# A change to a kernel

A Trainium2 kernel in Tile for eight cores. Each change is traced through the code before it is run; then its result is given, and at the end why.

## The inputs

From the reference program:

~~~python
kernel_name = 'mk_macaron_d1_jaxref_r8_2306fb'
~~~

The reference program's inputs, by name, type and shape, before any split over the cores:

~~~text
L0_attn_x: bfloat16 [1, 1024, 256]
L0_attn_w_qkv: bfloat16 [256, 768]
L0_attn_w_g: bfloat16 [256, 256]
L0_attn_w_proj: bfloat16 [256, 256]
L0_attn_gn_weight: bfloat16 [256]
L0_attn_gn_bias: bfloat16 [256]
L0_ffn_gate_w: bfloat16 [256, 768]
L0_ffn_up_w: bfloat16 [256, 768]
L0_ffn_down_w: bfloat16 [768, 256]
L0_ffn_gate_scale: bfloat16 [768]
L0_ffn_up_scale: bfloat16 [768]
L0_ffn_down_scale: bfloat16 [256]
~~~

## The kernel

This version passes the check below.

~~~python
import ml_dtypes
import numpy as np
import concourse.bass as bass
import concourse.tile as tile
from concourse import mybir
from concourse.libnrt import PhysicalAddress, get_dma_mask_from_physical, logical_to_physical_core_id
F32 = mybir.dt.float32
BF16 = mybir.dt.bfloat16
FP16 = mybir.dt.float16
I16 = mybir.dt.int16
ACTF = mybir.ActivationFunctionType
ALU = mybir.AluOpType
AX = mybir.AxisListType
ENG = mybir.EngineType
EPS = 1e-5
GROUPS = [list(range(8))]
SENDERS = [(1, 2), (3, 4, 5), (6, 7)]
def input_shard_spec():
    return {"L0_attn_x": (None, ("core_a", "core_b", "hbm"), None)}
def _core_tables():
    C, H, D, T = 256, 16, 16, 1024
    d = np.arange(C)
    j = d // 2
    dim_scale = (2.0 * j + 0.4 * C) / (1.4 * C)
    inv_freq = 1.0 / 10000.0 ** (2.0 * j / C)
    pos = np.arange(T, dtype=np.float64)[:, None]
    scale = dim_scale[None, :] ** (pos / 512.0)
    ang = inv_freq[None, :] * pos
    gamma = 1.0 - 2.0 ** (-5.0 - (d // D))
    dec = gamma[None, :] ** pos
    sgn = np.where(d % 2 == 0, -1.0, 1.0)[None, :]
    cos, sin = np.cos(ang) * scale, np.sin(ang) * scale * sgn
    qf, kf = dec * D ** -0.5, 1.0 / dec
    tab = np.concatenate([cos * kf, sin * kf, cos * qf, sin * qf], axis=1)
    earlier = np.zeros((8, 128, 7, 128))
    for r in range(8):
        for c in range(r):
            earlier[r, :, c] = np.eye(128)
    return tab.astype(ml_dtypes.bfloat16), earlier.reshape(8 * 128, 7 * 128).astype(ml_dtypes.bfloat16)
def _consts():
    p = np.arange(128)
    causal = (p[:, None] % 64 <= np.arange(64)[None, :]).astype(np.float64)
    same = (p[:, None] // 16 == p[None, :] // 16).astype(np.float64)
    pair = (p[:, None] // 32 == p[None, :] // 32).astype(np.float64)
    blk32 = ((p[:, None] % 32) // 16 == np.arange(32)[None, :] // 16).astype(np.float64)
    rest = np.concatenate([same, same / 16.0, pair, causal, blk32], axis=1)
    return np.eye(128).astype(ml_dtypes.bfloat16), rest.astype(ml_dtypes.bfloat16)
def kernel(tc, ins, outs):
    nc = tc.nc
    pid = nc.sync.partition_id()
    tab_np, earlier_np = _core_tables()
    id_np, rest_np = _consts()
    dram = dict(
        tab=nc.inline_tensor(tab_np, name="xpos_tab"),
        earlier=nc.inline_tensor(earlier_np, name="earlier_chunks"),
        ident=nc.inline_tensor(id_np, name="ident_mat"),
        rest=nc.inline_tensor(rest_np, name="const_mats"),
    )
    with (
        tc.sbuf_pool(name="sb", bufs=1) as sb,
        tc.psum_pool(name="ps", bufs=7) as ps,
        tc.psum_pool(name="pw", bufs=1) as pw,
        tc.manual_schedule(engines={ENG.PE, ENG.Activation, ENG.DVE, ENG.Pool, ENG.SP}),
    ):
        _body(tc, nc, ins, outs, pid, dram, sb, ps, pw)
def _body(tc, nc, ins, outs, pid, dram, sb, ps, pw):
    V, A, G, P, S = nc.vector, nc.scalar, nc.gpsimd, nc.tensor, nc.sync
    out = outs[0]
    x = ins["L0_attn_x"]
    def bank(shape, dt=F32, name="bank"):
        return ps.tile(shape, dt, tag="b", name=name)
    def t(shape, dt, name):
        return sb.tile(shape, dt, name=name)
    x_sb = t([128, 256], BF16, "x_sb")
    S.dma_start(out=x_sb[:], in_=x[0])
    ident = t([128, 128], BF16, "ident")
    A.dma_start(out=ident[:], in_=dram["ident"][:, :])
    wg_r = t([128, 2, 768], BF16, "wg_r")
    wu_r = t([128, 2, 768], BF16, "wu_r")
    wd_r = t([128, 6, 256], BF16, "wd_r")
    gview = ins["L0_ffn_gate_w"][:, :].rearrange("(k p) i -> p k i", p=128)
    uview = ins["L0_ffn_up_w"][:, :].rearrange("(k p) i -> p k i", p=128)
    dview = ins["L0_ffn_down_w"][:, :].rearrange("(k p) o -> p k o", p=128)
    for h in range(2):
        s = slice(h * 384, (h + 1) * 384)
        S.dma_start(out=wg_r[:, :, s], in_=gview[:, :, s])
        S.dma_start(out=wu_r[:, :, s], in_=uview[:, :, s])
    for h in range(2):
        S.dma_start(out=wd_r[:, 3 * h:3 * h + 3, :], in_=dview[:, 3 * h:3 * h + 3, :])
    wqkv = t([128, 2, 768], BF16, "wqkv")
    qview = ins["L0_attn_w_qkv"][:, :].rearrange("(k p) i -> p k i", p=128)
    S.dma_start(out=wqkv[:, :, 512:768], in_=qview[:, :, 512:768])
    S.dma_start(out=wqkv[:, :, 0:512], in_=qview[:, :, 0:512])
    tab = t([128, 4, 256], BF16, "tab")
    S.dma_start(out=tab[:], in_=dram["tab"][bass.ds(pid * 128, 128), :].rearrange("p (a c) -> p a c", a=4))
    cst = t([128, 480], BF16, "cst")
    S.dma_start(out=cst[:], in_=dram["rest"][:, :])
    same16, blk16, pair = (cst[:, 128 * i:128 * i + 128] for i in range(3))
    causal, blk32 = cst[:, 384:448], cst[:, 448:480]
    wgt = t([128, 2, 256], BF16, "wgt")
    S.dma_start(out=wgt[:], in_=ins["L0_attn_w_g"][:, :].rearrange("(k p) i -> p k i", p=128))
    wpr = t([128, 2, 256], BF16, "wpr")
    S.dma_start(out=wpr[:], in_=ins["L0_attn_w_proj"][:, :].rearrange("(k p) i -> p k i", p=128))
    gnv = t([4, 128], BF16, "gnv")
    S.dma_start(out=gnv[0:2, :], in_=ins["L0_attn_gn_weight"][:].rearrange("(a b) -> a b", b=128))
    S.dma_start(out=gnv[2:4, :], in_=ins["L0_attn_gn_bias"][:].rearrange("(a b) -> a b", b=128))
    ds_b = t([128, 256], BF16, "ds_b")
    S.dma_start(out=ds_b[:], in_=ins["L0_ffn_down_scale"][:].unsqueeze(0).broadcast_to([128, 256]))
    mci = t([128, 7, 128], BF16, "mci")
    S.dma_start(out=mci[:], in_=dram["earlier"][bass.ds(pid * 128, 128), :].rearrange("p (c t) -> p c t", c=7))
    epst = t([128, 1], F32, "epst")
    V.memset(epst[:], EPS)
    eps2 = t([128, 1], F32, "eps2")
    V.memset(eps2[:], EPS * EPS)
    warm = t([128, 512], BF16, "warm")
    V.memset(warm[:], 0.0)
    A.preload_act_table_set("abs_reciprocal_sqrt_and_small")
    vec = t([14, 128], BF16, "vec")
    G.dma_start(out=vec[0:6, :], in_=ins["L0_ffn_gate_scale"][:].rearrange("(a b) -> a b", b=128))
    G.dma_start(out=vec[6:12, :], in_=ins["L0_ffn_up_scale"][:].rearrange("(a b) -> a b", b=128))
    G.dma_start(out=vec[12:14, :], in_=ins["L0_ffn_down_scale"][:].rearrange("(a b) -> a b", b=128))
    mhalf = t([128, 1], F32, "mhalf")
    G.memset(mhalf[:], -0.5)
    meanm = t([128, 128], BF16, "meanm")
    G.memset(meanm[:], 1.0 / 256)
    ones = t([128, 128], BF16, "ones")
    G.memset(ones[:], 1.0)
    v_eo = t([128, 544], BF16, "v_eo")
    G.memset(v_eo[:], 0.0)
    q_eo = t([128, 544], BF16, "q_eo")
    G.memset(q_eo[:], 0.0)
    allx = []
    for h, ranks in enumerate(SENDERS):
        a = t([128, len(ranks), 256], BF16, f"allx{h}")
        G.memset(a[:], 0.0)
        allx.append(a)
    wps = pw.tile([128, 512], F32, name="wps")
    def keep_warm(n, cols=512):
        for _ in range(n):
            P.matmul(wps[:, 0:cols], lhsT=warm[:, 0:128], rhs=warm[:, 0:cols], start=True, stop=True)
    def eo(tile_):
        v = tile_[:].rearrange("p (e x) -> p e x", e=2)[:, :, 0:256]
        return v.rearrange("p e (i z) -> p e i z", z=32)[:, :, :, 0:16]
    def by_parity(ap):
        return ap.rearrange("p (i e d) -> p e i d", e=2, d=16)
    Q0 = 2.0 ** -8 * (1 + 2.0 ** -13)
    BIG = 1.5 * 2.0 ** 30
    wg_q = t([128, 2, 768], FP16, "wg_q")
    wu_q = t([128, 2, 768], FP16, "wu_q")
    wd_q = t([128, 6, 256], FP16, "wd_q")
    def q1(dst, src, eng):
        if eng is A:
            A.mul(dst, src, Q0)
        elif eng is G:
            G.tensor_scalar(dst, src, Q0, 1.0, ALU.mult, ALU.mult)
        else:
            V.tensor_scalar(dst, src, Q0, None, ALU.mult)
    def q2(dst):
        hi = dst.bitcast(I16)
        V.tensor_scalar(hi, hi, BIG, BIG, ALU.add, ALU.subtract)
    h0, h1 = slice(0, 384), slice(384, 768)
    keep_warm(8)
    st1 = t([128, 6], F32, "st1")
    V.bn_stats(st1[:], x_sb[:])
    mv1 = t([128, 2], F32, "mv1")
    V.bn_aggr(mv1[:], st1[:])
    rs1 = t([128, 1], F32, "rs1")
    A.activation(rs1[:], mv1[:, 1:2], ACTF.Abs_reciprocal_sqrt, bias=epst[:])
    A.preload_act_table_set("silu_and_others")
    xc1 = t([128, 256], BF16, "xc1")
    V.tensor_scalar(xc1[:], x_sb[:], mv1[:, 0:1], None, ALU.subtract)
    xn1 = t([128, 256], BF16, "xn1")
    V.tensor_scalar(xn1[:], xc1[:], rs1[:], None, ALU.mult)
    q1(wg_q[:, :, h0], wg_r[:, :, h0], V)
    q2(wg_q[:, :, h0])
    q1(wu_q[:, :, h0], wu_r[:, :, h0], G)
    def transposes(src, name):
        tp = bank([128, 2, 128], BF16, name)
        for m in range(2):
            P.transpose(tp[:, m, :], src[:, m * 128:(m + 1) * 128], ident[:])
        return tp
    xnp = transposes(xn1, "xnp")
    xcp = transposes(xc1, "xcp")
    xT1 = t([128, 2, 128], BF16, "xT1")
    A.copy(xT1[:], xnp[:])
    xcT = t([128, 2, 128], BF16, "xcT")
    A.copy(xcT[:], xcp[:])
    vps = bank([128, 14], BF16, "vps")
    P.transpose(vps[:], vec[:], ident[:14, :14])
    vecs = t([128, 14], F32, "vecs")
    V.tensor_scalar(vecs[:, 0:12], vps[:, 0:12], 256.0, None, ALU.mult)
    V.tensor_scalar(vecs[:, 12:14], vps[:, 12:14], 128.0, None, ALU.mult)
    def gate_up(i, xT, nm):
        c = slice(i * 128, (i + 1) * 128)
        pg = bank([128, 128], name=f"{nm}pg{i}")
        for k in range(2):
            P.matmul(pg[:], lhsT=wg_q[:, k, c], rhs=xT[:, k, :], start=k == 0, stop=k == 1)
        pu = bank([128, 128], name=f"{nm}pu{i}")
        for k in range(2):
            P.matmul(pu[:], lhsT=wu_q[:, k, c], rhs=xT[:, k, :], start=k == 0, stop=k == 1)
        return pg, pu
    def act_gate(i, pg, sg):
        A.activation(sg[:, i, :], pg[:], ACTF.Silu, scale=vecs[:, i:i + 1])
    def fuse(i, pu, sg, fT):
        V.scalar_tensor_tensor(fT[:, i, :], pu[:], vecs[:, 6 + i:7 + i], sg[:, i, :], op0=ALU.mult, op1=ALU.mult)
    fT1 = t([128, 6, 128], BF16, "fT1")
    sg1 = t([128, 6, 128], BF16, "sg1")
    acc1 = bank([128, 2, 128], name="acc1")
    def down_T(i):
        for m in range(2):
            P.matmul(
                acc1[:, m, :], lhsT=wd_q[:, i, m * 128:(m + 1) * 128], rhs=fT1[:, i, :],
                start=i == 0 and m == 0, stop=i == 5 and m == 1,
            )
    d0, d1 = wd_q[:, 0:3, :], wd_q[:, 3:6, :]
    q1(wg_q[:, :, h1], wg_r[:, :, h1], V)
    q2(wu_q[:, :, h0])
    q2(wg_q[:, :, h1])
    q1(wu_q[:, :, h1], wu_r[:, :, h1], G)
    q1(d0, wd_r[:, 0:3, :], G)
    for i in range(6):
        pg, pu = gate_up(i, xT1, "f1")
        act_gate(i, pg, sg1)
        fuse(i, pu, sg1, fT1)
        if i == 1:
            q2(wu_q[:, :, h1])
        if i == 3:
            q2(d0)
    q1(d1, wd_r[:, 3:6, :], A)
    q2(d1)
    for i in range(6):
        down_T(i)
    keep_warm(2)
    vw = wqkv[:, :, 512:768].rearrange("p k (h d) -> p k h d", d=16)
    vsum = t([128, 2, 16], F32, "vsum")
    V.tensor_reduce(vsum[:], vw, axis=AX.X, op=ALU.add)
    vmean = t([128, 2, 16], F32, "vmean")
    G.tensor_scalar(vmean[:], vsum[:], -1.0 / 16, 1.0, ALU.mult, ALU.mult)
    for k in range(2):
        G.tensor_tensor(vw[:, k], vw[:, k], vmean[:, k].unsqueeze(2).broadcast_to([128, 16, 16]), op=ALU.add)
    dsh = t([128, 256], BF16, "dsh")
    G.tensor_scalar(dsh[:], ds_b[:], 128.0, 1.0, ALU.mult, ALU.mult)
    wds = t([128, 6, 256], BF16, "wds")
    def scale_down(i):
        G.tensor_tensor(wds[:, i, :], wd_q[:, i, :], dsh[:], op=ALU.mult)
    for i in range(2):
        scale_down(i)
    xa = t([128, 2, 128], BF16, "xa")
    for m in range(2):
        V.scalar_tensor_tensor(
            xa[:, m, :], acc1[:, m, :], vecs[:, 12 + m:13 + m], xcT[:, m, :], op0=ALU.mult, op1=ALU.add
        )
    mps = bank([128, 128], name="mps")
    for m in range(2):
        P.matmul(mps[:], lhsT=meanm[:], rhs=xa[:, m, :], start=m == 0, stop=m == 1)
    keep_warm(1)
    xT2 = t([128, 2, 128], BF16, "xT2")
    V.tensor_tensor(xT2[:], xa[:], mps[:].unsqueeze(1).broadcast_to([128, 2, 128]), op=ALU.subtract)
    kvp = bank([128, 512], name="kvp")
    for k in range(2):
        P.matmul(kvp[:], lhsT=xT2[:, k, :], rhs=wqkv[:, k, 256:768], start=k == 0, stop=k == 1)
    sqe = t([128, 2, 128], BF16, "sqe")
    A.activation(sqe[:], xT2[:], ACTF.Square, scale=float((EPS / 256) ** 0.5))
    qp = bank([128, 256], name="qp")
    for k in range(2):
        P.matmul(qp[:], lhsT=xT2[:, k, :], rhs=wqkv[:, k, 0:256], start=k == 0, stop=k == 1)
    vcol = bank([128, 1], name="vcol")
    for k in range(2):
        P.matmul(vcol[:], lhsT=sqe[:, k, :], rhs=ones[:, 0:1], start=k == 0, stop=k == 1)
    def swapped(ap):
        return ap.rearrange("p (a two) -> p a two", two=2)[:, :, ::-1]
    def pairs(ap):
        return ap.rearrange("p (a two) -> p a two", two=2)
    q_sb = t([128, 256], BF16, "q_sb")
    q_sw = t([128, 256], BF16, "q_sw")
    A.copy(q_sb[:], qp[:])
    A.copy(pairs(q_sw[:]), swapped(qp[:]))
    gp = bank([128, 256], name="gp")
    for k in range(2):
        P.matmul(gp[:], lhsT=xT2[:, k, :], rhs=wgt[:, k, :], start=k == 0, stop=k == 1)
    gps = bank([128, 4], BF16, "gps")
    P.transpose(gps[:], gnv[:], ident[:4, :4])
    keep_warm(1)
    wprc = t([128, 2, 256], BF16, "wprc")
    psum = t([128, 2], F32, "psum")
    V.tensor_reduce(psum[:], wpr[:], axis=AX.X, op=ALU.add)
    kt1 = t([128, 256], BF16, "kt1")
    kt2 = t([128, 256], BF16, "kt2")
    krow = t([128, 256], BF16, "krow")
    V.tensor_mul(kt1[:], kvp[:, 0:256], tab[:, 0, :])
    ve2 = t([128, 1], F32, "ve2")
    V.tensor_scalar(ve2[:], vcol[:], 1.0 / EPS, EPS, ALU.mult, ALU.add)
    rsq2 = t([128, 1], F32, "rsq2")
    V.reciprocal(rsq2[:], ve2[:])
    V.tensor_mul(pairs(kt2[:]), swapped(kvp[:, 0:256]), pairs(tab[:, 1, :]))
    rs2 = t([128, 1], F32, "rs2")
    G.tensor_tensor(rs2[:], ve2[:], mhalf[:], op=ALU.pow)
    V.tensor_add(krow[:], kt1[:], kt2[:])
    A.mul(eo(v_eo), by_parity(kvp[:, 256:512]), rsq2[:])
    def state(dst, rows):
        for i in range(4):
            for m in range(2):
                for e in range(2):
                    o = m * 128 + 32 * i
                    P.matmul(
                        dst[32 * i:32 * i + 32, m, :], lhsT=krow[rows, o:o + 32],
                        rhs=v_eo[rows, e * 256 + o:e * 256 + o + 32], start=e == 0, stop=e == 1,
                    )
    ktp = transposes(krow, "ktp")
    up = bank([128, 2, 32], name="up")
    state(up, slice(0, 128))
    ua = bank([128, 2, 32], name="ua")
    state(ua, slice(0, 64))
    keep_warm(2)
    qt1 = t([128, 256], BF16, "qt1")
    qt2 = t([128, 256], BF16, "qt2")
    V.tensor_mul(qt1[:], q_sb[:], tab[:, 2, :])
    V.tensor_mul(qt2[:], q_sw[:], tab[:, 3, :])
    ub = t([128, 64], BF16, "ub")
    V.tensor_mul(
        ub[:].rearrange("p (m d) -> p m d", m=2), up[:], blk32.unsqueeze(1).broadcast_to([128, 2, 32])
    )
    V.tensor_add(eo(q_eo), by_parity(qt1[:]), by_parity(qt2[:]))
    kT = t([128, 2, 128], BF16, "kT")
    A.copy(kT[:], ktp[:])
    sgr = t([128, 256], BF16, "sgr")
    A.activation(sgr[:], gp[:], ACTF.Silu, scale=rs2[:])
    uas = t([128, 2, 32], BF16, "uas")
    A.copy(uas[:], ua[:])
    A.preload_act_table_set("abs_reciprocal_sqrt_and_small")
    allu = t([128, 8, 64], BF16, "allu")
    with tc.collective(replica_groups=GROUPS, shared_outs=[allu[:]], sems=1) as cc:
        (recv,) = cc.sems
        inc = cc.remote_dma_broadcast_einops(allu[:], ub[:], remote_sem=recv, repeat="R p f -> S p R f")
        cc.wait_inc(recv, inc, acquire=[allu[:]])
    pbu = t([128, 2, 128], BF16, "pbu")
    for m in range(2):
        G.tensor_tensor(
            pbu[:, m, :].rearrange("p (j d) -> p j d", j=4),
            uas[:, m, :].unsqueeze(1).broadcast_to([128, 4, 32]),
            same16.rearrange("p (j d) -> p j d", j=4), op=ALU.mult,
        )
    sgp = transposes(sgr, "sgp")
    gns = t([128, 4], F32, "gns")
    A.copy(gns[:], gps[:])
    sgw = t([128, 2, 128], BF16, "sgw")
    sgb = t([128, 2, 128], BF16, "sgb")
    for m in range(2):
        A.mul(sgw[:, m, :], sgp[:, m, :], gns[:, m:m + 1])
    qeoT = t([128, 2, 2, 128], BF16, "qeoT")
    for e in range(2):
        qtp = bank([128, 2, 128], BF16, f"qtp{e}")
        for m in range(2):
            P.transpose(qtp[:, m, :], q_eo[:, e * 256 + m * 128:e * 256 + (m + 1) * 128], ident[:])
        V.tensor_copy(qeoT[:, :, e, :], qtp[:])
    keep_warm(1)
    halves = [slice(0, 64), slice(64, 128)]
    scs = []
    for i in range(4):
        r = slice(32 * i, 32 * i + 32)
        sc = bank([128, 4, 64], name=f"sc{i}")
        for h in halves:
            for m in range(2):
                P.matmul(sc[h, 2 * m:2 * m + 2, :], lhsT=kT[r, m, h], rhs=qeoT[r, m, :, h], start=True, stop=True)
        scs.append(sc)
    cb = causal.unsqueeze(1).broadcast_to([128, 4, 64])
    scm = [t([128, 4, 64], BF16, f"scm{i}") for i in range(4)]
    scr = [None, None] + [t([128, 4, 64], BF16, f"scr{i}") for i in (2, 3)]
    V.tensor_mul(scm[0][:], scs[0][:], cb)
    A.copy(scr[2][:], scs[2][:])
    G.tensor_tensor(scm[2][:], scr[2][:], cb, op=ALU.mult)
    V.tensor_mul(scm[1][:], scs[1][:], cb)
    A.copy(scr[3][:], scs[3][:])
    V.tensor_mul(scm[3][:], scr[3][:], cb)
    for m in range(2):
        A.mul(sgb[:, m, :], sgp[:, m, :], gns[:, 2 + m:3 + m])
    for i in range(2, 6):
        scale_down(i)
    pp = bank([128, 2, 32], name="pp")
    for c in range(7):
        P.matmul(pp[:], lhsT=mci[:, c, :], rhs=allu[:, c, :], start=c == 0, stop=c == 6)
    pb = t([128, 2, 128], BF16, "pb")
    V.tensor_mul(
        pb[:].rearrange("p m (j d) -> p m j d", j=4),
        pp[:].unsqueeze(2).broadcast_to([128, 2, 4, 32]),
        pair.rearrange("p (j d) -> p j d", j=4).unsqueeze(1).broadcast_to([128, 2, 4, 32]),
    )
    ys = [bank([128, 2, 64], name=f"y{h}") for h in range(2)]
    for i in (0, 1, 3, 2):
        for m in range(2):
            for e in range(2):
                o = m * 128 + 32 * i
                for h, rows in enumerate(halves):
                    P.matmul(
                        ys[h][32 * i:32 * i + 32, m, :], lhsT=v_eo[rows, e * 256 + o:e * 256 + o + 32],
                        rhs=scm[i][rows, 2 * m + e, :], start=m == 0 and e == 0, stop=False,
                    )
    for m in range(2):
        for e in range(2):
            P.matmul(
                ys[1][:, m, :], lhsT=pbu[:, m, :], rhs=qeoT[:, m, e, halves[1]], start=False, stop=False
            )
    for h in range(2):
        for m in range(2):
            for e in range(2):
                P.matmul(
                    ys[h][:, m, :], lhsT=pb[:, m, :], rhs=qeoT[:, m, e, halves[h]],
                    start=False, stop=m == 1 and e == 1,
                )
    var = bank([128, 2, 128], name="var")
    for k in range(2):
        P.matmul(
            var[:], lhsT=ones[:], rhs=sqe[:, k, :].unsqueeze(1).broadcast_to([128, 2, 128]),
            start=k == 0, stop=False,
        )
    ysq = t([128, 2, 128], BF16, "ysq")
    ysw = t([128, 2, 128], BF16, "ysw")
    for h, rows in enumerate(halves):
        A.activation(ysq[:, :, rows], ys[h][:], ACTF.Square)
    for h in (1, 0):
        V.tensor_mul(ysw[:, :, halves[h]], ys[h][:], sgw[:, :, halves[h]])
    pmean = t([128, 2], F32, "pmean")
    V.tensor_scalar(pmean[:], psum[:], 1.0 / 256, None, ALU.mult)
    for k in range(2):
        V.tensor_scalar(wprc[:, k, :], wpr[:, k, :], pmean[:, k:k + 1], None, ALU.subtract)
    x2T = bank([128, 2, 128], name="x2T")
    P.matmul(x2T[:], lhsT=ident[:], rhs=xT2[:], start=True, stop=False)
    P.matmul(var[:], lhsT=blk16, rhs=ysq[:], start=False, stop=True)
    rsg = t([128, 2, 128], BF16, "rsg")
    A.activation(rsg[:], var[:], ACTF.Abs_reciprocal_sqrt, bias=eps2[:])
    accR = bank([128, 256], name="accR")
    P.matmul(accR[:], lhsT=ident[:], rhs=x_sb[:], start=True, stop=False)
    for m in range(2):
        P.matmul(accR[:], lhsT=sgb[:, m, :], rhs=wpr[:, m, :], start=False, stop=False)
    for m in range(2):
        for k in range(2):
            P.matmul(x2T[:, m, :], lhsT=wprc[:, k, m * 128:(m + 1) * 128], rhs=sgb[:, k, :], start=False, stop=False)
    og = t([128, 2, 128], BF16, "og")
    V.tensor_mul(og[:], ysw[:], rsg[:])
    for m in range(2):
        for k in range(2):
            P.matmul(
                x2T[:, m, :], lhsT=wprc[:, k, m * 128:(m + 1) * 128], rhs=og[:, k, :],
                start=False, stop=m == 1 and k == 1,
            )
    sq3 = t([128, 2, 128], BF16, "sq3")
    A.activation(sq3[:], x2T[:], ACTF.Square, scale=1.0 / 16)
    x3 = t([128, 2, 128], BF16, "x3")
    V.tensor_copy(x3[:], x2T[:])
    for i in range(2):
        P.matmul(accR[:], lhsT=fT1[:, i, :], rhs=wds[:, i, :], start=False, stop=False)
    var3 = bank([128, 128], name="var3")
    for k in range(2):
        P.matmul(var3[:], lhsT=ones[:], rhs=sq3[:, k, :], start=k == 0, stop=k == 1)
    for i in range(2, 6):
        P.matmul(accR[:], lhsT=fT1[:, i, :], rhs=wds[:, i, :], start=False, stop=False)
    rs3 = t([128, 128], BF16, "rs3")
    A.activation(rs3[:], var3[:], ACTF.Abs_reciprocal_sqrt, bias=epst[:])
    A.preload_act_table_set("silu_and_others")
    xT3 = t([128, 2, 128], BF16, "xT3")
    V.tensor_mul(xT3[:], x3[:], rs3[:].unsqueeze(1).broadcast_to([128, 2, 128]))
    fT2 = t([128, 6, 128], BF16, "fT2")
    sg2 = t([128, 6, 128], BF16, "sg2")
    for i in range(6):
        pg, pu = gate_up(i, xT3, "f2")
        act_gate(i, pg, sg2)
        fuse(i, pu, sg2, fT2)
        if i == 2:
            for m in range(2):
                P.matmul(accR[:], lhsT=og[:, m, :], rhs=wpr[:, m, :], start=False, stop=False)
    for i in range(6):
        P.matmul(accR[:], lhsT=fT2[:, i, :], rhs=wds[:, i, :], start=False, stop=i == 5)
    fin = t([128, 256], BF16, "fin")
    A.copy(fin[:], accR[:])
    S.dma_start(out=out[0, 0:128, :], in_=fin[:])
    with tc.collective(
        replica_groups=GROUPS, shared_outs=[a[:] for a in allx], sems=len(SENDERS)
    ) as cc:
        for arm in tc.SwitchCoreId([ENG.Pool], n=256):
            rank = arm.logical % 8
            first = arm.logical - rank
            def phys(r):
                return logical_to_physical_core_id(first + r, arm.node_id_4, trn_type="TRN2")
            def mask(r):
                return get_dma_mask_from_physical(phys(r), phys(0))
            if rank == 0:
                cc.wait_entry_barrier(synchronizes=[a[:] for a in allx])
                for h, ranks in enumerate(SENDERS):
                    total = sum(bin(mask(r)).count("1") for r in ranks)
                    cc.wait_inc(cc.sems[h], total, acquire=[allx[h][:]])
            else:
                pa = PhysicalAddress.from_phys(phys(0), node_id=arm.node_id_4)
                for h, ranks in enumerate(SENDERS):
                    if rank in ranks:
                        cc.remote_dma(
                            allx[h][:, rank - ranks[0], :], fin[:], remote_sem=cc.sems[h], pid=pa.pnc,
                            routing_id=pa.rid, dma_engine_mask=mask(rank),
                        )
    for h, ranks in enumerate(SENDERS):
        rows = slice(128 * ranks[0], 128 * ranks[-1] + 128)
        S.dma_start(out=out[0, rows, :].rearrange("(r p) f -> p r f", p=128), in_=allx[h][:])
~~~

## The check

Each version is built for the chip and then run in the instruction-level simulator with its race detector on. The run must end, and the outputs must be finite and agree with the reference within bounds. A version can fail by a data race, a semaphore race, a deadlock, NaN or inf, wrong values, a read of memory that it has not written, or a refusal by the build. The simulator fills memory that was never written with NaN and refuses most reads of bytes that still belong to an earlier tile. Tile gives a tile its slot at its first write; tiles of one tag take their slots in the order in which the code first writes them, while other ready work may be reordered; a deadlock over slots is found when the kernel is built.

## Change 1, to the kernel above

~~~diff
--- before.py
+++ after.py
@@ -104,6 +104,8 @@
     gnv = t([4, 128], BF16, "gnv")
     S.dma_start(out=gnv[0:2, :], in_=ins["L0_attn_gn_weight"][:].rearrange("(a b) -> a b", b=128))
     S.dma_start(out=gnv[2:4, :], in_=ins["L0_attn_gn_bias"][:].rearrange("(a b) -> a b", b=128))
+    gs_b = t([128, 768], BF16, "gs_b")
+    S.dma_start(out=gs_b[:], in_=ins["L0_ffn_gate_scale"][:].unsqueeze(0).broadcast_to([128, 768]))
     ds_b = t([128, 256], BF16, "ds_b")
     S.dma_start(out=ds_b[:], in_=ins["L0_ffn_down_scale"][:].unsqueeze(0).broadcast_to([128, 256]))
     mci = t([128, 7, 128], BF16, "mci")
@@ -129,11 +131,6 @@
     G.memset(v_eo[:], 0.0)
     q_eo = t([128, 544], BF16, "q_eo")
     G.memset(q_eo[:], 0.0)
-    allx = []
-    for h, ranks in enumerate(SENDERS):
-        a = t([128, len(ranks), 256], BF16, f"allx{h}")
-        G.memset(a[:], 0.0)
-        allx.append(a)
     wps = pw.tile([128, 512], F32, name="wps")
     def keep_warm(n, cols=512):
         for _ in range(n):
@@ -159,7 +156,7 @@
         hi = dst.bitcast(I16)
         V.tensor_scalar(hi, hi, BIG, BIG, ALU.add, ALU.subtract)
     h0, h1 = slice(0, 384), slice(384, 768)
-    keep_warm(8)
+    keep_warm(7)
     st1 = t([128, 6], F32, "st1")
     V.bn_stats(st1[:], x_sb[:])
     mv1 = t([128, 2], F32, "mv1")
@@ -173,7 +170,7 @@
     V.tensor_scalar(xn1[:], xc1[:], rs1[:], None, ALU.mult)
     q1(wg_q[:, :, h0], wg_r[:, :, h0], V)
     q2(wg_q[:, :, h0])
-    q1(wu_q[:, :, h0], wu_r[:, :, h0], G)
+    q1(wu_q[:, :, h0], wu_r[:, :, h0], V)
     def transposes(src, name):
         tp = bank([128, 2, 128], BF16, name)
         for m in range(2):
@@ -187,9 +184,6 @@
     A.copy(xcT[:], xcp[:])
     vps = bank([128, 14], BF16, "vps")
     P.transpose(vps[:], vec[:], ident[:14, :14])
-    vecs = t([128, 14], F32, "vecs")
-    V.tensor_scalar(vecs[:, 0:12], vps[:, 0:12], 256.0, None, ALU.mult)
-    V.tensor_scalar(vecs[:, 12:14], vps[:, 12:14], 128.0, None, ALU.mult)
     def gate_up(i, xT, nm):
         c = slice(i * 128, (i + 1) * 128)
         pg = bank([128, 128], name=f"{nm}pg{i}")
@@ -213,8 +207,11 @@
                 start=i == 0 and m == 0, stop=i == 5 and m == 1,
             )
     d0, d1 = wd_q[:, 0:3, :], wd_q[:, 3:6, :]
+    q2(wu_q[:, :, h0])
     q1(wg_q[:, :, h1], wg_r[:, :, h1], V)
-    q2(wu_q[:, :, h0])
+    vecs = t([128, 14], F32, "vecs")
+    V.tensor_scalar(vecs[:, 0:12], vps[:, 0:12], 256.0, None, ALU.mult)
+    V.tensor_scalar(vecs[:, 12:14], vps[:, 12:14], 128.0, None, ALU.mult)
     q2(wg_q[:, :, h1])
     q1(wu_q[:, :, h1], wu_r[:, :, h1], G)
     q1(d0, wd_r[:, 0:3, :], G)
@@ -226,8 +223,9 @@
             q2(wu_q[:, :, h1])
         if i == 3:
             q2(d0)
-    q1(d1, wd_r[:, 3:6, :], A)
-    q2(d1)
+        if i == 5:
+            q1(d1, wd_r[:, 3:6, :], A)
+            q2(d1)
     for i in range(6):
         down_T(i)
     keep_warm(2)
@@ -240,11 +238,24 @@
         G.tensor_tensor(vw[:, k], vw[:, k], vmean[:, k].unsqueeze(2).broadcast_to([128, 16, 16]), op=ALU.add)
     dsh = t([128, 256], BF16, "dsh")
     G.tensor_scalar(dsh[:], ds_b[:], 128.0, 1.0, ALU.mult, ALU.mult)
+    allx = []
+    for h, ranks in enumerate(SENDERS):
+        a = t([128, len(ranks), 256], BF16, f"allx{h}")
+        G.memset(a[:], 0.0)
+        allx.append(a)
     wds = t([128, 6, 256], BF16, "wds")
+    wg2 = t([128, 2, 768], BF16, "wg2")
+    gs2 = t([128, 768], BF16, "gs2")
+    G.tensor_scalar(gs2[:], gs_b[:], 256.0, 1.0, ALU.mult, ALU.mult)
+    def fold(j):
+        k, h = j % 2, slice(384 * (j // 2), 384 * (j // 2) + 384)
+        G.tensor_tensor(wg2[:, k, h], wg_q[:, k, h], gs2[:, h], op=ALU.mult)
     def scale_down(i):
-        G.tensor_tensor(wds[:, i, :], wd_q[:, i, :], dsh[:], op=ALU.mult)
-    for i in range(2):
-        scale_down(i)
+        G.scalar_tensor_tensor(
+            wds[:, i, :], wd_q[:, i, :], vecs[:, 6 + i:7 + i], dsh[:], op0=ALU.mult, op1=ALU.mult
+        )
+    for j in range(2):
+        fold(j)
     xa = t([128, 2, 128], BF16, "xa")
     for m in range(2):
         V.scalar_tensor_tensor(
@@ -256,17 +267,20 @@
     keep_warm(1)
     xT2 = t([128, 2, 128], BF16, "xT2")
     V.tensor_tensor(xT2[:], xa[:], mps[:].unsqueeze(1).broadcast_to([128, 2, 128]), op=ALU.subtract)
-    kvp = bank([128, 512], name="kvp")
-    for k in range(2):
-        P.matmul(kvp[:], lhsT=xT2[:, k, :], rhs=wqkv[:, k, 256:768], start=k == 0, stop=k == 1)
+    kp = bank([128, 256], name="kp")
+    for k in range(2):
+        P.matmul(kp[:], lhsT=xT2[:, k, :], rhs=wqkv[:, k, 256:512], start=k == 0, stop=k == 1)
+    vp = bank([128, 256], name="vp")
+    for k in range(2):
+        P.matmul(vp[:], lhsT=xT2[:, k, :], rhs=wqkv[:, k, 512:768], start=k == 0, stop=k == 1)
     sqe = t([128, 2, 128], BF16, "sqe")
     A.activation(sqe[:], xT2[:], ACTF.Square, scale=float((EPS / 256) ** 0.5))
+    vcol = bank([128, 1], name="vcol")
+    for k in range(2):
+        P.matmul(vcol[:], lhsT=sqe[:, k, :], rhs=ones[:, 0:1], start=k == 0, stop=k == 1)
     qp = bank([128, 256], name="qp")
     for k in range(2):
         P.matmul(qp[:], lhsT=xT2[:, k, :], rhs=wqkv[:, k, 0:256], start=k == 0, stop=k == 1)
-    vcol = bank([128, 1], name="vcol")
-    for k in range(2):
-        P.matmul(vcol[:], lhsT=sqe[:, k, :], rhs=ones[:, 0:1], start=k == 0, stop=k == 1)
     def swapped(ap):
         return ap.rearrange("p (a two) -> p a two", two=2)[:, :, ::-1]
     def pairs(ap):
@@ -274,7 +288,6 @@
     q_sb = t([128, 256], BF16, "q_sb")
     q_sw = t([128, 256], BF16, "q_sw")
     A.copy(q_sb[:], qp[:])
-    A.copy(pairs(q_sw[:]), swapped(qp[:]))
     gp = bank([128, 256], name="gp")
     for k in range(2):
         P.matmul(gp[:], lhsT=xT2[:, k, :], rhs=wgt[:, k, :], start=k == 0, stop=k == 1)
@@ -287,16 +300,17 @@
     kt1 = t([128, 256], BF16, "kt1")
     kt2 = t([128, 256], BF16, "kt2")
     krow = t([128, 256], BF16, "krow")
-    V.tensor_mul(kt1[:], kvp[:, 0:256], tab[:, 0, :])
+    V.tensor_mul(kt1[:], kp[:], tab[:, 0, :])
     ve2 = t([128, 1], F32, "ve2")
     V.tensor_scalar(ve2[:], vcol[:], 1.0 / EPS, EPS, ALU.mult, ALU.add)
     rsq2 = t([128, 1], F32, "rsq2")
     V.reciprocal(rsq2[:], ve2[:])
-    V.tensor_mul(pairs(kt2[:]), swapped(kvp[:, 0:256]), pairs(tab[:, 1, :]))
+    V.tensor_mul(pairs(kt2[:]), swapped(kp[:]), pairs(tab[:, 1, :]))
     rs2 = t([128, 1], F32, "rs2")
     G.tensor_tensor(rs2[:], ve2[:], mhalf[:], op=ALU.pow)
     V.tensor_add(krow[:], kt1[:], kt2[:])
-    A.mul(eo(v_eo), by_parity(kvp[:, 256:512]), rsq2[:])
+    A.mul(eo(v_eo), by_parity(vp[:]), rsq2[:])
+    A.copy(pairs(q_sw[:]), swapped(qp[:]))
     def state(dst, rows):
         for i in range(4):
             for m in range(2):
@@ -311,16 +325,15 @@
     state(up, slice(0, 128))
     ua = bank([128, 2, 32], name="ua")
     state(ua, slice(0, 64))
-    keep_warm(2)
     qt1 = t([128, 256], BF16, "qt1")
     qt2 = t([128, 256], BF16, "qt2")
     V.tensor_mul(qt1[:], q_sb[:], tab[:, 2, :])
     V.tensor_mul(qt2[:], q_sw[:], tab[:, 3, :])
+    V.tensor_add(eo(q_eo), by_parity(qt1[:]), by_parity(qt2[:]))
     ub = t([128, 64], BF16, "ub")
     V.tensor_mul(
         ub[:].rearrange("p (m d) -> p m d", m=2), up[:], blk32.unsqueeze(1).broadcast_to([128, 2, 32])
     )
-    V.tensor_add(eo(q_eo), by_parity(qt1[:]), by_parity(qt2[:]))
     kT = t([128, 2, 128], BF16, "kT")
     A.copy(kT[:], ktp[:])
     sgr = t([128, 256], BF16, "sgr")
@@ -341,18 +354,16 @@
             same16.rearrange("p (j d) -> p j d", j=4), op=ALU.mult,
         )
     sgp = transposes(sgr, "sgp")
-    gns = t([128, 4], F32, "gns")
-    A.copy(gns[:], gps[:])
-    sgw = t([128, 2, 128], BF16, "sgw")
-    sgb = t([128, 2, 128], BF16, "sgb")
-    for m in range(2):
-        A.mul(sgw[:, m, :], sgp[:, m, :], gns[:, m:m + 1])
     qeoT = t([128, 2, 2, 128], BF16, "qeoT")
     for e in range(2):
         qtp = bank([128, 2, 128], BF16, f"qtp{e}")
         for m in range(2):
             P.transpose(qtp[:, m, :], q_eo[:, e * 256 + m * 128:e * 256 + (m + 1) * 128], ident[:])
         V.tensor_copy(qeoT[:, :, e, :], qtp[:])
+    pmean = t([128, 2], F32, "pmean")
+    V.tensor_scalar(pmean[:], psum[:], 1.0 / 256, None, ALU.mult)
+    for k in range(2):
+        V.tensor_scalar(wprc[:, k, :], wpr[:, k, :], pmean[:, k:k + 1], None, ALU.subtract)
     keep_warm(1)
     halves = [slice(0, 64), slice(64, 128)]
     scs = []
@@ -372,10 +383,18 @@
     V.tensor_mul(scm[1][:], scs[1][:], cb)
     A.copy(scr[3][:], scs[3][:])
     V.tensor_mul(scm[3][:], scr[3][:], cb)
+    gns = t([128, 4], F32, "gns")
+    A.copy(gns[:], gps[:])
+    sgw = t([128, 2, 128], BF16, "sgw")
+    sgb = t([128, 2, 128], BF16, "sgb")
+    for m in range(2):
+        A.mul(sgw[:, m, :], sgp[:, m, :], gns[:, m:m + 1])
     for m in range(2):
         A.mul(sgb[:, m, :], sgp[:, m, :], gns[:, 2 + m:3 + m])
-    for i in range(2, 6):
+    for i in range(6):
         scale_down(i)
+    for j in range(2, 4):
+        fold(j)
     pp = bank([128, 2, 32], name="pp")
     for c in range(7):
         P.matmul(pp[:], lhsT=mci[:, c, :], rhs=allu[:, c, :], start=c == 0, stop=c == 6)
@@ -400,6 +419,14 @@
             P.matmul(
                 ys[1][:, m, :], lhsT=pbu[:, m, :], rhs=qeoT[:, m, e, halves[1]], start=False, stop=False
             )
+    var = bank([128, 2, 128], name="var")
+    for k in range(2):
+        P.matmul(
+            var[:], lhsT=ones[:], rhs=sqe[:, k, :].unsqueeze(1).broadcast_to([128, 2, 128]),
+            start=k == 0, stop=False,
+        )
+    x2T = bank([128, 2, 128], name="x2T")
+    P.matmul(x2T[:], lhsT=ident[:], rhs=xT2[:], start=True, stop=False)
     for h in range(2):
         for m in range(2):
             for e in range(2):
@@ -407,29 +434,18 @@
                     ys[h][:, m, :], lhsT=pb[:, m, :], rhs=qeoT[:, m, e, halves[h]],
                     start=False, stop=m == 1 and e == 1,
                 )
-    var = bank([128, 2, 128], name="var")
-    for k in range(2):
-        P.matmul(
-            var[:], lhsT=ones[:], rhs=sqe[:, k, :].unsqueeze(1).broadcast_to([128, 2, 128]),
-            start=k == 0, stop=False,
-        )
     ysq = t([128, 2, 128], BF16, "ysq")
     ysw = t([128, 2, 128], BF16, "ysw")
     for h, rows in enumerate(halves):
         A.activation(ysq[:, :, rows], ys[h][:], ACTF.Square)
     for h in (1, 0):
         V.tensor_mul(ysw[:, :, halves[h]], ys[h][:], sgw[:, :, halves[h]])
-    pmean = t([128, 2], F32, "pmean")
-    V.tensor_scalar(pmean[:], psum[:], 1.0 / 256, None, ALU.mult)
-    for k in range(2):
-        V.tensor_scalar(wprc[:, k, :], wpr[:, k, :], pmean[:, k:k + 1], None, ALU.subtract)
-    x2T = bank([128, 2, 128], name="x2T")
-    P.matmul(x2T[:], lhsT=ident[:], rhs=xT2[:], start=True, stop=False)
     P.matmul(var[:], lhsT=blk16, rhs=ysq[:], start=False, stop=True)
     rsg = t([128, 2, 128], BF16, "rsg")
     A.activation(rsg[:], var[:], ACTF.Abs_reciprocal_sqrt, bias=eps2[:])
     accR = bank([128, 256], name="accR")
-    P.matmul(accR[:], lhsT=ident[:], rhs=x_sb[:], start=True, stop=False)
+    for m in range(2):
+        P.matmul(accR[:, m * 128:(m + 1) * 128], lhsT=xa[:, m, :], rhs=ident[:], start=m == 0, stop=False)
     for m in range(2):
         P.matmul(accR[:], lhsT=sgb[:, m, :], rhs=wpr[:, m, :], start=False, stop=False)
     for m in range(2):
@@ -447,13 +463,12 @@
     A.activation(sq3[:], x2T[:], ACTF.Square, scale=1.0 / 16)
     x3 = t([128, 2, 128], BF16, "x3")
     V.tensor_copy(x3[:], x2T[:])
-    for i in range(2):
-        P.matmul(accR[:], lhsT=fT1[:, i, :], rhs=wds[:, i, :], start=False, stop=False)
     var3 = bank([128, 128], name="var3")
     for k in range(2):
         P.matmul(var3[:], lhsT=ones[:], rhs=sq3[:, k, :], start=k == 0, stop=k == 1)
-    for i in range(2, 6):
-        P.matmul(accR[:], lhsT=fT1[:, i, :], rhs=wds[:, i, :], start=False, stop=False)
+    for m in range(2):
+        P.matmul(accR[:], lhsT=og[:, m, :], rhs=wpr[:, m, :], start=False, stop=False)
+    keep_warm(1)
     rs3 = t([128, 128], BF16, "rs3")
     A.activation(rs3[:], var3[:], ACTF.Abs_reciprocal_sqrt, bias=epst[:])
     A.preload_act_table_set("silu_and_others")
@@ -461,17 +476,21 @@
     V.tensor_mul(xT3[:], x3[:], rs3[:].unsqueeze(1).broadcast_to([128, 2, 128]))
     fT2 = t([128, 6, 128], BF16, "fT2")
     sg2 = t([128, 6, 128], BF16, "sg2")
-    for i in range(6):
-        pg, pu = gate_up(i, xT3, "f2")
-        act_gate(i, pg, sg2)
-        fuse(i, pu, sg2, fT2)
-        if i == 2:
-            for m in range(2):
-                P.matmul(accR[:], lhsT=og[:, m, :], rhs=wpr[:, m, :], start=False, stop=False)
+    for j in range(3):
+        two = slice(2 * j, 2 * j + 2)
+        pg = bank([128, 2, 128], name=f"f2pg{j}")
+        pu = bank([128, 2, 128], name=f"f2pu{j}")
+        for dst, w in ((pg, wg2), (pu, wu_q)):
+            for i in range(2):
+                c = slice(256 * j + 128 * i, 256 * j + 128 * i + 128)
+                for k in range(2):
+                    P.matmul(dst[:, i, :], lhsT=w[:, k, c], rhs=xT3[:, k, :], start=k == 0, stop=k == 1)
+        A.activation(sg2[:, two, :], pg[:], ACTF.Silu)
+        V.scalar_tensor_tensor(fT2[:, two, :], pu[:], 256.0, sg2[:, two, :], op0=ALU.mult, op1=ALU.mult)
     for i in range(6):
         P.matmul(accR[:], lhsT=fT2[:, i, :], rhs=wds[:, i, :], start=False, stop=i == 5)
     fin = t([128, 256], BF16, "fin")
-    A.copy(fin[:], accR[:])
+    V.tensor_scalar(fin[:], accR[:], mv1[:, 0:1], None, ALU.add)
     S.dma_start(out=out[0, 0:128, :], in_=fin[:])
     with tc.collective(
         replica_groups=GROUPS, shared_outs=[a[:] for a in allx], sems=len(SENDERS)
~~~

### Trace

**Step 1. Inventory of the diff.**
- Loads: new `gs_b` [128, 768] BF16, a broadcast of `L0_ffn_gate_scale`.
- The `allx` memsets move later on Pool. `keep_warm(8)` becomes 7.
- `q1(wu_q[:, :, h0]...)` moves from G to V. `vecs` is written later on V, so `vps` is released later.
- `q1(d1)` and `q2(d1)` move into trip `i == 5`.
- Pool: new `gs2`, `wg2` and `fold(j)`. `scale_down` becomes `G.scalar_tensor_tensor` with `vecs[:, 6 + i:7 + i]`, and all six calls come late.
- `kvp` splits into `kp` and `vp`. `vcol` precedes `qp`. The `q_sw` copy moves after `v_eo`.
- One `keep_warm(2)` goes, and `q_eo` is written before `ub`.
- `gns` and `sgw` move after the score copies. `pmean` and `wprc` move earlier. `var` and `x2T` start before the `pb` matmuls.
- `accR` starts from `xa` instead of `x_sb`. Both `fT1 @ wds` groups go, and `og @ wpr` moves up.
- Second FFN: three pairs of banks, `wg2` for the gate, a plain Silu, and a fuse with the constant 256.0.
- `fin` is `accR` plus `mv1[:, 0:1]` on V.

**Step 2. Loads, space and the moved quantisation.** Growth per partition is `gs_b` 1536 B + `gs2` 1536 B + `wg2` 3072 B, which is small. The slice `wu_q[:, :, h0]` is written by V's `q1`, then changed by V's `q2(wu_q[:, :, h0])`, then read by `gate_up(0)`. Tile tracks those dependencies. `q1(d1)` and `q2(d1)` still precede the `down_T` loop.

**Step 3. Can the later `vecs` block PSUM slots?** First writes run `xnp, xcp, vps, pg0, pu0, pg1, pu1`, which is seven. Trip 2 needs slots. `xnp` and `xcp` are released by A's two copies, and `vps` by V's two `tensor_scalar` lines. Directly before those on V stand `q2(wu_q h0)` and `q1(wg_q h1)`, which need SBUF and no PE result. `act_gate(0)` follows `vecs`. No cycle forms there.

**Step 4. Slots in the attention part.** After `acc1` and `mps` come `kp, vp, vcol, qp, gp`, which fill seven. `gps` is the eighth. `acc1` was released by the `xa` lines and `mps` by the `xT2` line, both ahead on V. `ktp` then makes seven live: kp, vp, vcol, qp, gp, gps, ktp. Its transpose waits for `krow`, behind V's reads of `kp` and `vcol`, so `up` and `ua` can take those slots. `vp` is read by `A.mul(eo(v_eo)...)`, which waits only for `rsq2` and `vp`. A's earlier `q_sb` copy needs only `qp`.

**Step 5. `gps` now lives longer.** Its reader `A.copy(gns[:], gps[:])` comes after the `scr[3]` copy on A, which needs `sc3`. Live by then are `gps, sgp, sc0, sc1, sc2, sc3`, six. `qtp0` and `qtp1` are released by V's `tensor_copy` before the V score products. So `sc3` gets a slot without `gns`, and `pp` can be the seventh. Next, `y0`, `y1`, `var` and `x2T` need four slots. `sc0` to `sc3`, `gps` and `sgp` are drained by V and A lines that do not wait for those tiles; V's `pb`, which waits for `pp`, stands after all score reads. `accR`, `var3` and the `f2` pairs come after `ys` and `var` are read. Capacity holds.

**Step 6. Does the early start of `var` and `x2T` disturb `ys`?** Each is its own bank, so `start=True` clears only that bank's bits. `ys[h]` groups keep theirs.

**Step 7. `accR` from `xa`.** The matmul gives `out[t, c] = xa[c, m, t]`, the transpose back to token rows. At m=0 `start` is true over columns 0:128, and m=1 uses `start=False` on columns 128:256. The Trainium skill, "PSUM — Partial Sum Buffer", says that the first flag clears the bits of the whole bank and that a later write on a clear bit overwrites. So columns 128:256 take m=1's data cleanly. Numerically, `xa` is `x - mean` plus the first FFN's half output, since `acc1` is scaled by `vecs[12 + m]` = 128·ds. Adding `mv1[:, 0:1]` restores the mean per token. That accounts for removing `fT1 @ wds`.

**Step 8. Gate fold.** `fold(0)`: k=0, h=0:384; `fold(1)`: k=1, same h; `fold(2)` and `fold(3)`: 384:768. All of `wg2` is written. `gs2` holds 256·gate_scale along the columns, matching the column index of `wg_q`. Originally Silu took `vecs[:, i]` = 256·gate_scale on the output partition, which is the same column. Plain Silu is therefore right.

**Step 9. Bank use in the new loop.** For j=0, `pg[:, 0, :]` finishes k=0,1 before `pg[:, 1, :]` starts. The second start clears bits but not data, and the first group adds nothing afterwards. j=1 covers columns 256 to 511, j=2 covers 512 to 767. A and V read whole tiles after all writes. No loss occurs.

**Step 10. Up-scale fold: do the constants balance?** `Q0` is about 2^-8, so `wu_q` and `wd_q` hold weights divided by 256. `q2` only rounds bit patterns through `BIG` and leaves that scale. In the passing code:
- fuse: `fT2 = pu * vecs[6+i] * sg`, with `vecs[6+i] = 256·us`.
- `wds = wd_q * dsh`, with `dsh = 128·ds`.
- Product: `pu·sg·wd_q · 256·us · 128·ds`.

After the change:
- fuse: `V.scalar_tensor_tensor(fT2[:, two, :], pu[:], 256.0, sg2...)`, so 256·pu·sg.
- `scale_down`: `wd_q * vecs[6+i] * dsh`, which is `wd_q · 256·us · 128·ds`.
- Product: `pu·sg·wd_q · 256 · 256·us · 128·ds`.

The factor 256 appears twice. Is it removed elsewhere? `V.tensor_scalar(vecs[:, 0:12], vps[:, 0:12], 256.0, ...)` still carries it for columns 6 to 11. `dsh` still carries 128.0, `wu_q` is the unchanged tile, and `fin` only adds the mean. Nothing divides. The second FFN's term enters `accR` 256 times too large.

**Step 11. Is that visible or unbounded?** A single product stays far within F32 and BF16 range for ordinary inputs, so it stays finite. The input magnitudes are not printed, but a residual term multiplied by 256 should exceed any normal bound.

**Step 12. Operands of the new Pool instruction.** `wds`, `wd_q`, `vecs` and `dsh` are all in SBUF, so the rule against Pool in PSUM is kept. The Trainium skill does not say whether this form is accepted on Pool; a small risk of refusal remains. `vecs` is written on V before these reads, and `wd_q` after `q2(d1)`.

**Step 13. Moved memsets and the gather.** The `allx` memsets still precede the final collective, and `shared_outs` names the tiles. `fin`, now written by V, is read by both the DMA and the remote sends under Tile's tracking.

**Step 14. Weighing.** Slots, ordering and the residual rewrite appear sound. The doubled 256 of Step 10 holds on every schedule and scales the second FFN's whole contribution. A build refusal of the Pool form would come earlier but has no support in the printed lines. The forecast is finite, wrong outputs.

Verdict before the run: it gives wrong values (chance of passing: 4 in 100).

### Result

The version was refused by the build.

~~~text
ValueError: I-461: Engine Pool is invalid for TensorScalarPtr instruction. Must be DVE. A scalar_tensor_tensor runs only on the Vector engine (DVE), and the compiler refuses the program. Use nc.vector.scalar_tensor_tensor
~~~

## Trying a fix

The build refuses a `scalar_tensor_tensor` on Pool and demands DVE. The change turned `scale_down` from `G.tensor_tensor` into `G.scalar_tensor_tensor`; it is the only such call on `G`, made six times. Step 12 saw only a small risk there. The repair here issues it on `V`. Its operands `wd_q`, `vecs` and `dsh` are all in SBUF and complete well before the call. A pointer-scalar form on `G` may meet the same refusal. A second fault stands behind it: Step 10's arithmetic holds. The fuse applies 256, `vecs[:, 6 + i:7 + i]` another 256, and `dsh` 128, where 256 times 128 is wanted. FFN1 needs `vecs` as it is, while `dsh` serves only `scale_down`, so `dsh` takes 128 / 256 = 0.5.

~~~diff
--- before.py
+++ after.py
@@ -238,5 +238,5 @@
         G.tensor_tensor(vw[:, k], vw[:, k], vmean[:, k].unsqueeze(2).broadcast_to([128, 16, 16]), op=ALU.add)
     dsh = t([128, 256], BF16, "dsh")
-    G.tensor_scalar(dsh[:], ds_b[:], 128.0, 1.0, ALU.mult, ALU.mult)
+    G.tensor_scalar(dsh[:], ds_b[:], 0.5, 1.0, ALU.mult, ALU.mult)
     allx = []
     for h, ranks in enumerate(SENDERS):
@@ -252,5 +252,5 @@
         G.tensor_tensor(wg2[:, k, h], wg_q[:, k, h], gs2[:, h], op=ALU.mult)
     def scale_down(i):
-        G.scalar_tensor_tensor(
+        V.scalar_tensor_tensor(
             wds[:, i, :], wd_q[:, i, :], vecs[:, 6 + i:7 + i], dsh[:], op0=ALU.mult, op1=ALU.mult
         )
~~~

No `scalar_tensor_tensor` is left on Pool, and the second FFN again carries 256 times 128. The six calls now stand on `V` after the score products and before `pb`. They wait only for early SBUF tiles, take no PSUM slot and add no space, so no cycle forms. What remains is rounding: `wg2` and `wds` now hold folded scales in BF16, and `accR` starts from BF16 `xa`. That risk seems modest, so a pass is likely. Chance of passing: 85 in 100.

The patched version passed the check.

The run confirms that the build accepts `scale_down` on `V` and that the outputs agree with the reference; the patched version was not run on a chip. The patch cures the refusal. It gives up Pool for the six calls, which now stand in `V`'s queue ahead of `pb`. Issuing the calls on `V` was not the only possible repair: two `G.tensor_tensor` products, with the column of `vecs` broadcast as the kernel broadcasts `vmean`, avoid the refused form as well, but that was not run. Neither hunk was run alone, so the need for the `dsh` hunk rests on Step 10's arithmetic and not on a run. The fuse's 256.0 was another place for it.

## Why change 1 failed

The rule comes from the message: a `scalar_tensor_tensor` is accepted only on the Vector engine. Before the change `scale_down` used `G.tensor_tensor`, and every `scalar_tensor_tensor` stood on `V`, so the rule was kept.

The second fault, which the build stopped short of, rests on arithmetic: a power of two taken out by `Q0` may be restored once per quantised weight. `dsh` at 0.5 leaves the second FFN the same total factor as in the passing kernel.

On a chip. The build refuses this version, so no program exists and nothing reaches a chip.

The trace in hindsight. Step 12 went wrong. It checked that the operands lie in SBUF and are written before the reads, but left the form as "a small risk of refusal". Step 14 put that aside as having "no support in the printed lines", so its forecast of finite, wrong outputs was false: the build refused the version before it had any values. Legality of the operation on its engine was never settled, although a refusal precedes any value. The printed code gave a warning: every `scalar_tensor_tensor` in the passing kernel stands on `V`, while the calls on `G` are only `tensor_scalar`, `tensor_tensor`, `memset` and `dma_start`. That is a hint and not a proof; the rule itself is in the message.

Step 10's arithmetic is supported by the code, and the patched version, which balances the factor, passed. It was not the first failure, and its wrong values were not run.

Step 8 holds: `fold(0)` and `fold(1)` come early, and the later `for j in range(2, 4)` completes `wg2` before the second FFN reads it.

To carry over. When a change puts an operation on Pool in a form that the kernel has used only on the Vector engine, check that the engine accepts that instruction before checking its values; `scalar_tensor_tensor` is accepted only on the Vector engine.
